# A change to a kernel

A Trainium2 kernel in raw Bass. Each change is traced through the code before it is run; then its result is given, and at the end why.

## The inputs

From the reference program:

~~~python
kernel_name = 'mk_adaln_attn_ffn_d2_seqx_r4_0cb072'
~~~

The reference program's inputs, by name, type and shape:

~~~text
x: float32 [8, 512, 256]
condB_tauraws: float32 [8]
cond_256: float32 [8, 64]
condB_bn2: float32 [8]
cond_1024: float32 [8, 256]
itok_B_0_7: int32 [8]
itok_B_0_6: int32 [8]
L0_cond_tau_ctx: float32 []
L0_cond_Wg: float32 [256, 512]
L0_cond_bg: float32 [256]
L0_cond_Wn1: float32 [64, 256]
L0_cond_bn1: float32 [64]
L0_cond_Wsoma: float32 [256, 256]
L0_cond_bsoma: float32 [256]
L0_cond_Wtemp: float32 [256, 256]
L0_cond_btemp: float32 [256]
L0_cond_Wout: float32 [256, 256]
L0_cond_gamma: float32 [256]
L0_cond_beta: float32 [256]
L0_attn_W_in: float32 [1024, 256]
L0_attn_conv_w: float32 [512, 1, 4]
L0_attn_conv_b: float32 [512]
L0_attn_W_x: float32 [96, 512]
L0_attn_W_dt: float32 [512, 64]
L0_attn_b_dt: float32 [512]
L0_attn_A_raw: float32 [16, 512]
L0_attn_D: float32 [512]
L0_attn_W_out: float32 [256, 512]
L0_cond2_weight: float32 [8, 256, 256]
L0_cond2_bias: float32 [8, 256]
L0_ffn_Wg: float32 [256, 8]
L0_ffn_bg: float32 [8]
L0_ffn_W1: float32 [8, 256, 512]
L0_ffn_b1: float32 [8, 512]
L0_ffn_W2: float32 [8, 512, 256]
L0_ffn_b2: float32 [8, 256]
L1_cond_wi: float32 [1024, 256]
L1_cond_wo: float32 [256, 1024]
L1_cond_common_wi_a: float32 [16, 256]
L1_cond_common_wi_b: float32 [1024, 16]
L1_cond_common_wo_a: float32 [16, 1024]
L1_cond_common_wo_b: float32 [256, 16]
L1_cond_experts_wi_a: float32 [8, 16, 256]
L1_cond_experts_wi_b: float32 [8, 1024, 16]
L1_cond_experts_wo_a: float32 [8, 16, 1024]
L1_cond_experts_wo_b: float32 [8, 256, 16]
L1_attn_Wq: float32 [512, 256]
L1_attn_Wk: float32 [512, 256]
L1_attn_Wv: float32 [2048, 256]
L1_cond2_down_w: float32 [8, 256, 128]
L1_cond2_down_b: float32 [8, 128]
L1_cond2_up_w: float32 [8, 128, 256]
L1_cond2_up_b: float32 [8, 256]
L1_cond2_ln_g: float32 [8, 256]
L1_cond2_ln_b: float32 [8, 256]
L1_ffn_Wg: float32 [256, 32]
L1_ffn_W1: float32 [32, 256, 128]
L1_ffn_W2: float32 [32, 128, 256]
L1_ffn_W3: float32 [32, 256, 128]
L1_ffn_Ws1: float32 [256, 256]
L1_ffn_Ws2: float32 [256, 256]
L1_ffn_Ws3: float32 [256, 256]
~~~

## The kernel

This version passes the check below. Parts that the changes do not touch are left out, as marked.

~~~python
from contextlib import ExitStack
import numpy as np
import concourse.bass as bass
from concourse import mybir
F32 = mybir.dt.float32
BF16 = mybir.dt.bfloat16
I32 = mybir.dt.int32
ALU = mybir.AluOpType
ACT = mybir.ActivationFunctionType
X = mybir.AxisListType.X
P = 128
B = 8
T = 512
TT = T // P
# ... lines 15 to 20 left out
NS = 16
# ... lines 22 to 26 left out
R = 16
NH, RH = 8, 64
E1, K1, H1 = 32, 4, 128
ES = 2
N = B * T
CAP = 4 * (B * T * K1) // E1
EPS = 1e-5
GATE_EPS = 1e-9
TEMP = 5.0
class Mixture:
    def __init__(self, experts, chosen, most):
        self.E, self.K = experts, chosen
        self.cap = most
        self.region = most
        tiles = N * chosen // P + experts
        self.tiles = (tiles + 3) // 4 * 4
        self.spare = experts * most
        self.none = self.spare + self.tiles * P
        self.places = self.none + P
        self.dropped = self.tiles * P
M0 = Mixture(E0, K0, N)
M1 = Mixture(E1, K1, CAP)
class Chain:
    def __init__(self, eng, sem):
        self.eng, self.sem, self.n = eng, sem, 0
    def step(self, ins):
        ins.then_inc(self.sem, 1)
        self.n += 1
    def all_but(self, k):
        if self.n > k:
            self.eng.wait_ge(self.sem, self.n - k)
    def link(self, ins):
        self.step(ins)
        self.eng.wait_ge(self.sem, self.n)
def build(nc, a, out):
    with ExitStack() as ctx:
        uses = {}
        def sb(name, shape, dt=F32, scope=ctx):
            uses[name] = uses.get(name, 0) + 1
            return scope.enter_context(nc.sbuf_tensor(f"{name}_{uses[name]}", shape, dt))
        sems = []
        def sem(name):
            s = ctx.enter_context(nc.semaphore(name))
            sems.append(s)
            return s
        ps = ctx.enter_context(nc.psum_tensor("ps", [P, 8, 512], F32))
        ident = sb("ident", [P, P])
        ones = sb("ones", [P, P])
        mean = sb("mean", [P, P])
        tri = sb("tri", [P, P])
        epst = sb("epst", [P, 1])
        zero_ids = sb("zero_ids", [P, M1.places // P], I32)
        zero_row = sb("zero_row", [1, D])
        off = sb("off", [P, E0 + E1])
        steps = sb("steps", [P, N // P])
# ... lines 82 to 87 stand in the diff
        y = sb("y", [P, DC, T])
        ids = sb("ids", [1, 2], I32)
        tab_e = sb("tab_e", [1, M1.tiles], I32)
        tab_r = sb("tab_r", [1, M1.tiles], I32)
        def dram(name, shape, dt=F32):
            return nc.dram_tensor(name, shape, dt).ap()
        for M, n in ((M0, "0"), (M1, "1")):
            M.rows = dram("rows" + n, [N, D])
            M.list = dram("list" + n, [M.places, 1], I32)
            M.outs = dram("outs" + n, [M.dropped + 1, D])
            M.place = dram("place" + n, [B, P, TT * M.K])
            M.weight = dram("weight" + n, [B, P, TT * M.K])
        x1d = dram("x1d", [B, P, DC, T])
        resd = dram("resd", [B, P, TT, D])
        masks = sem("masks_made")
        scratch = sem("scratch_cleared")
        with nc.Block() as block:
            @block.gpsimd
            def _(pool):
                for t, v in ((epst, EPS), (ones, 1.0), (mean, 1.0 / D), (ident, 0.0), (tri, 1.0), (carry, 0.0),
# ... lines 108 to 114 stand in the diff
                                   base=0, pattern=[[1, P]], channel_multiplier=-1).then_inc(masks, 1)
                small = dict(allow_small_or_imprecise_dtypes=True)
                pool.iota(off[:, 0:E0], pattern=[[M0.region, E0]], base=-1, channel_multiplier=0, **small).then_inc(masks, 1)
                pool.iota(off[:, E0:], pattern=[[M1.region, E1]], base=-1, channel_multiplier=0, **small).then_inc(masks, 1)
                pool.iota(steps[:, :], pattern=[[P, N // P]], base=0, channel_multiplier=0, **small).then_inc(masks, 1)
                pool.iota(tile_no[:, :], pattern=[[1, M1.tiles]], base=0, channel_multiplier=0, **small).then_inc(masks, 1)
                pool.iota(eno[:, :], pattern=[[1, E1]], base=0, channel_multiplier=0, **small).then_inc(masks, 1)
                pool.iota(tok[:, :], pattern=[[P, TT]], base=0, channel_multiplier=1, **small).then_inc(masks, 1)
            @block.sync
            def _(sp):
                sp.wait_ge(masks, 8)
                for M in (M0, M1):
                    sp.dma_start(M.list.rearrange("(p f) o -> p (f o)", p=P),
                                 zero_ids[:, 0:M.places // P]).then_inc(scratch, 16)
                    sp.dma_start(M.outs[M.dropped:M.dropped + 1, :], zero_row[:, :]).then_inc(scratch, 16)
                sp.wait_ge(scratch, 64)
        def load_first(st):
            def sb(name, shape, dt=F32):
                return st.enter_context(nc.sbuf_tensor("w_" + name, shape, dt))
            Wg = sb("Wg", [P, 4, D])
# ... lines 135 to 162 left out
            clear = sem("padding_cleared")
            su = sem("setup_step")
            exps = sem("setup_exps")
            with nc.Block() as block:
                @block.gpsimd
                def _(pool):
                    for t in (Wn2, Wdt, h1, dts, sel):
                        pool.memset(t[:], 0.0).then_inc(clear, 1)
                    for g in range(3):
                        pool.wait_ge(clear, 5 + g)
                        pool.affine_select(out=sel[:, :, :], in_=sel[:, :, :], compare_op=ALU.not_equal, fill=1.0,
                                           base=-32 * g, pattern=[[-1, 2 * NS], [0, P]],
                                           channel_multiplier=1).then_inc(clear, 1)
                @block.sync
                def _(sp):
                    for t, name in loads:
                        sp.dma_start(t if isinstance(t, bass.AP) else t[:], a[name]).then_inc(ld, 16)
                    sp.dma_start(tau[:, 0:NTR], a["tau"].partition_broadcast(P)).then_inc(ld, 16)
                    sp.dma_start(tau[:, NTR:NTR + 1], a["tau_ctx"].partition_broadcast(P)).then_inc(ld, 16)
                    sp.dma_start(bn2[:, :], a["bn2"].partition_broadcast(P)).then_inc(ld, 16)
                    sp.dma_start(bg0[:, :], a["bg0"].partition_broadcast(P)).then_inc(ld, 16)
                    sp.wait_ge(clear, 2)
                    sp.dma_start(Wn2[0:HN, :], a["Wn2"]).then_inc(ld, 16)
                    sp.dma_start(Wdt[0:DTR, :], a["Wdt"]).then_inc(ld, 16)
                    sp.wait_ge(ld, 16 * (len(loads) + 6))
                @block.scalar
                def _(act):
                    act.wait_ge(ld, 16 * (len(loads) + 6))
                    act.wait_ge(exps, 1)
                    act.activation(alpha[:, :], tau[:, :], ACT.Exp).then_inc(exps, 1)
                    act.activation(An[:, :, :], An[:, :, :], ACT.Exp).then_inc(exps, 1)
                    act.wait_ge(exps, 4)
                    act.activation(blend[:, :, :], blend[:, :, :], ACT.Exp).then_inc(exps, 1)
# ... lines 196 to 221 left out
        def load_second(st):
            def sb(name, shape, dt=F32):
                return st.enter_context(nc.sbuf_tensor("w_" + name, shape, dt))
# ... lines 225 to 230 left out
            Wg1 = sb("Wg1", [P, DC, E1])
            Wq = sb("Wq", [P, DC, NH * RH])
            Wk = sb("Wk", [P, DC, NH * RH])
            Wv = sb("Wv", [P, DC, NH * D])
            Wsh = sb("Wsh", [P, ES, 2 * DC * H1 + D])
            low = sb("low", [P, 2, T])
            ld = sem("second_weights_loaded")
            clear = sem("second_padding_cleared")
            with nc.Block() as block:
                @block.gpsimd
# ... lines 241 to 246 stand in the diff
                def _(sp):
                    for t, name in ((wi, "wi"), (wo, "wo"), (Ai[:, :, 0:R], "Aic"), (Ao[:, :, 0:R], "Aoc"), (Wg1, "Wg1"),
                                    (Wq, "Wq"), (Wk, "Wk"), (Wv, "Wv"), (Wsh, "Wsh")):
                        sp.dma_start(t if isinstance(t, bass.AP) else t[:], a[name]).then_inc(ld, 16)
                    sp.wait_ge(clear, 2)
                    sp.dma_start(Bi[0:R, :], a["Bic"]).then_inc(ld, 16)
                    sp.dma_start(Bo[0:R, :], a["Boc"]).then_inc(ld, 16)
                    sp.wait_ge(ld, 16 * 11)
            return wi, wo, Ai, Bi, Ao, Bo, Wg1, Wq, Wk, Wv, Wsh, low
        for M, n in ((M0, "first"), (M1, "second")):
            M.listed = sem(f"tokens_listed_{n}")
# ... lines 258 to 286 left out
        r_pl = sem("route_places_ready")
# ... lines 288 to 307 left out
        def product(pe, dst, pairs, done=None):
            for i, (lhsT, rhs) in enumerate(pairs):
                last = pe.matmul(dst, lhsT, rhs, start=(i == 0), stop=(i == len(pairs) - 1))
            if done is not None:
                last.then_inc(done, 1)
        def choose(dve, ch, gate_exp, logits, probs, tmp, srt, small, E, K):
            def wide(t):
                return t.unsqueeze(2).to_broadcast([P, TT, E])
            ch.link(dve.tensor_reduce(small[:, 0, :], logits, X, ALU.max))
            dve.tensor_tensor(probs, logits, wide(small[:, 0, :]), ALU.subtract).then_inc(gate_exp, 1)
            dve.wait_ge(gate_exp, 2)
            ch.link(dve.tensor_reduce(small[:, 1, :], probs, X, ALU.add))
            ch.link(dve.reciprocal(small[:, 1, :], small[:, 1, :]))
            ch.link(dve.tensor_tensor(probs, probs, wide(small[:, 1, :]), ALU.mult))
            for t in range(TT):
                ch.step(dve.max(srt[:, t, :], probs[:, t, :]))
            ch.all_but(0)
            kth = srt[:, :, K - 1:K].to_broadcast([P, TT, E])
            ch.link(dve.tensor_tensor(tmp[:, 0], probs, kth, ALU.is_gt))
            ch.link(dve.tensor_tensor(tmp[:, 1], probs, kth, ALU.is_equal))
            ch.link(dve.tensor_reduce(small[:, 2, :], tmp[:, 0], X, ALU.add))
            for t in range(TT):
# ... lines 330 to 335 stand in the diff
                soma = sb("soma", [P, DC, T], scope=st)
                wg = sb("wg", [P, DC, T], scope=st)
                gated = sb("gated", [P, DC, T], scope=st)
                mod = sb("mod", [P, NTR, T], scope=st)
                gm = sb("gm", [P, DC, T], scope=st)
                tr = sb("tr", [P, DC, T], scope=st)
                tempo = sb("tempo", [P, DC, T], scope=st)
                tg = sb("tg", [P, DC, T], scope=st)
                sg = sb("sg", [P, DC, T], scope=st)
                sq = sb("sq", [P, DC, T], scope=st)
                std = sb("std", [P, T], scope=st)
# ... lines 347 to 352 stand in the diff
                    @block.tensor
                    def _(pe):
                        pe.wait_ge(c_in, 16)
                        product(pe, ps[0:HN, 0, :], [(Wn1[:, k, :], x[:, k, :]) for k in range(DC)], c_h1)
                        for j in range(DC):
                            product(pe, ps[:, 1 + j, :], [(Wsoma[:, k, j * P:(j + 1) * P], x[:, k, :])
                                                          for k in range(DC)], c_soma)
                        pe.wait_ge(c_ctx, DC)
                        for j in range(DC):
                            product(pe, ps[:, 3 + j, :],
                                    [(Wg[:, k, j * P:(j + 1) * P], x[:, k, :]) for k in range(DC)]
# ... lines 364 to 565 left out
                        def _(act):
                            for n in range(NS):
                                if n >= 2:
                                    act.wait_ge(s_h, n - 1)
                                for j in range(JI):
                                    act.activation(dA[:, n % 2, j, :], dl[:, j, :], ACT.Exp,
                                                   scale=An[:, j, n:n + 1]).then_inc(s_da, 1)
# ... lines 573 to 619 left out
        def finish_choice(dve, ch, tmp, small, E, K):
            ch.link(dve.tensor_scalar(small[:, 2, :], small[:, 2, :], -1.0, float(K), ALU.mult, ALU.add))
            ch.link(dve.tensor_tensor(tmp[:, 2], tmp[:, 2], small[:, 2, :].unsqueeze(2).to_broadcast([P, TT, E]),
# ... lines 623 to 625 left out
        def subject_layer(b):
            with ExitStack() as st:
# ... lines 628 to 630 left out
                with nc.Block() as block:
                    @block.sync
                    def _(sp):
                        sp.dma_start(ids[0:1, 0:1], a["subject"][b]).then_inc(f_id, 16)
                        sp.wait_ge(f_id, 16)
                        subject = sp.value_load(ids[0:1, 0:1], min_val=0, max_val=7)
                        sp.dma_start(ws[:, :], a["Wsub"][subject]).then_inc(f_w, 16)
                        sp.dma_start(x1d[b], x[:, :, :]).then_inc(f_st, 16)
                        sp.wait_ge(f_st, 16)
                    @block.tensor
                    def _(pe):
                        pe.wait_ge(f_w, 16)
                        for j in range(DC):
                            product(pe, ps[:, j, :], [(wsub[:, k, j * P:(j + 1) * P], x[:, k, :]) for k in range(DC)],
                                    f_y)
                    @block.scalar
                    def _(act):
                        for j in range(DC):
                            act.wait_ge(f_y, j + 1)
                            act.activation(y[:, j, :], ps[:, j, :], ACT.Identity, bias=bsub[:, j:j + 1]).then_inc(f_ya, 1)
        def route(b, M, Wr, scale, bias=None, limit=False, renorm=False, shared=None):
            E, K = M.E, M.K
            base = off[:, 0:E0] if M is M0 else off[:, E0:]
            with ExitStack() as st:
                pb = sb("pb", [P, TT, E], scope=st)
                lg = sb("lg", [P, TT, E], scope=st)
                wgt = sb("wgt", [P, TT, E], scope=st)
                tmp = sb("tmp", [P, 3, TT, E], scope=st)
# ... lines 659 to 667 stand in the diff
                    hh = sb("hh", [P, ES, T], scope=st)
                    res = sb("res", [P, TT, D], scope=st)
                with nc.Block() as block:
                    @block.tensor
                    def _(pe):
                        for t in range(TT):
                            product(pe, ps[:, 6, t * E:(t + 1) * E], [(y[:, k, t * P:(t + 1) * P], Wr[:, k, :])
                                                                      for k in range(DC)], r_lg)
                        for t in range(TT):
                            for j in range(DC):
# ... lines 678 to 720 left out
                    def _(dve):
# ... lines 722 to 728 left out
                        choose(dve, ch, r_ex, logits, pb[:, :, :], tmp, srt, small, E, K)
                        finish_choice(dve, ch, tmp, small, E, K)
# ... lines 731 to 737 left out
                        if renorm:
                            ch.link(dve.tensor_reduce(small[:, 3, :], wgt[:, :, :], X, ALU.add))
                            ch.link(dve.tensor_scalar(small[:, 3, :], small[:, 3, :], GATE_EPS, None, ALU.add))
                            ch.link(dve.reciprocal(small[:, 3, :], small[:, 3, :]))
                            ch.link(dve.tensor_tensor(wgt[:, :, :], wgt[:, :, :],
                                                      small[:, 3, :].unsqueeze(2).to_broadcast([P, TT, E]), ALU.mult))
# ... lines 744 to 747 left out
                        ch.step(dve.tensor_tensor(carry[:, 0:E], carry[:, 0:E], ps[:, 7, TT * E:(TT + 1) * E], ALU.add))
                        if limit:
                            ch.link(dve.tensor_scalar(tmp[:, 2], tmp[:, 1], float(M.cap), None, ALU.is_le))
                            ch.link(dve.tensor_tensor(tmp[:, 0], tmp[:, 0], tmp[:, 2], ALU.mult))
                            ch.link(dve.tensor_tensor(wgt[:, :, :], wgt[:, :, :], tmp[:, 2], ALU.mult))
                        ch.link(dve.tensor_tensor(tmp[:, 1], tmp[:, 1], base.unsqueeze(1).to_broadcast([P, TT, E]),
                                                  ALU.add))
                        ch.link(dve.tensor_scalar(tmp[:, 1], tmp[:, 1], -1.0, float(M.none), ALU.mult, ALU.add))
                        ch.link(dve.tensor_tensor(tmp[:, 1], tmp[:, 1], tmp[:, 0], ALU.mult))
                        for t in range(TT):
# ... lines 758 to 765 stand in the diff
                            ch.link(dve.tensor_tensor(tmp[:, 2], tmp[:, 1], srt[:, :, k:k + 1].to_broadcast([P, TT, E]),
                                                      ALU.is_equal))
                            ch.link(dve.tensor_tensor(tmp[:, 2], tmp[:, 2], wgt[:, :, :], ALU.mult))
                            dve.tensor_reduce(pw[:, :, k], tmp[:, 2], X, ALU.add).then_inc(r_pl, 1)
                            dve.wait_ge(r_pl, k + 3)
                        if shared is not None:
                            dve.wait_ge(h_st, 2)
                            for i in range(2):
                                dve.wait_ge(h_dn, 2 * i + 2)
# ... lines 775 to 788 stand in the diff
                        sp.wait_ge(r_rd, 1)
                        sp.dma_start(M.rows.rearrange("(b t p) d -> b p t d", b=B, p=P)[b], rows[:, :, :]).then_inc(r_out, 16)
                        sp.wait_ge(r_pl, 2 + K)
                        sp.dma_start(M.place[b], pl[:, :, :].rearrange("p t k -> p (t k)")).then_inc(r_out, 16)
                        sp.dma_start(M.weight[b], pw[:, :, :].rearrange("p t k -> p (t k)")).then_inc(r_out, 16)
                        if shared is not None:
                            sp.wait_ge(h_acc, 2)
                            sp.dma_start(resd[b], res[:, :, :]).then_inc(r_out, 16)
                        sp.wait_ge(r_out, 16 * (4 if shared is not None else 3))
        def experts(M, wu, wd, wname, biases=None):
            E, NT = M.E, M.tiles
            width = wu.shape[3]
            JK = wd.shape[2]
            with ExitStack() as st:
# ... lines 803 to 807 left out
                idt = sb("idt", [P, 4], I32, scope=st)
                hold = sb("hold", [1, 1], scope=st)
                xg = sb("xg", [P, 4, D], scope=st)
                xT = sb("xT", [P, 2, D], scope=st)
                pre = sb("pre", [P, 2, width], scope=st)
                hd = sb("hd", [P, 2, JK * P], scope=st)
                hT = sb("hT", [P, 2, JK * P], scope=st)
                og = sb("og", [P, 4, D], scope=st)
                with nc.Block() as block:
                    @block.sync
                    def _(sp):
# ... lines 819 to 824 stand in the diff
                        J = M.region // P
                        ch.link(dve.tensor_tensor(cmpn[:, :, :], carry[:, 0:E].unsqueeze(2).to_broadcast([P, E, J]),
                                                  steps[:, 0:J].unsqueeze(1).to_broadcast([P, E, J]), ALU.is_gt))
                        ch.link(dve.tensor_reduce(nt[:, :], cmpn[:, :, :], X, ALU.add))
                        ch.link(dve.tensor_tensor_scan(ends[:, :], nt[:, :], nt[:, :], 0.0, ALU.add, ALU.max))
                        ch.link(dve.tensor_tensor(le[:, :, :], ends[0:1, :].unsqueeze(1).to_broadcast([1, NT, E]),
                                                  tile_no[0:1, 0:NT].unsqueeze(2).to_broadcast([1, NT, E]), ALU.is_le))
                        ch.link(dve.tensor_reduce(ti[:, 0, :], le[:, :, :], X, ALU.add))
                        ch.link(dve.tensor_tensor(le[:, :, :], le[:, :, :],
                                                  nt[0:1, :].unsqueeze(1).to_broadcast([1, NT, E]), ALU.mult))
                        ch.link(dve.tensor_reduce(ti[:, 1, :], le[:, :, :], X, ALU.add))
                        ch.link(dve.tensor_tensor(ti[:, 1, :], tile_no[0:1, 0:NT], ti[:, 1, :], ALU.subtract))
                        ch.link(dve.tensor_scalar(ti[:, 2, :], ti[:, 0, :], float(E), None, ALU.is_equal))
                        ch.link(dve.tensor_scalar(ti[:, 1, :], ti[:, 1, :], float(P), None, ALU.mult))
                        ch.link(dve.scalar_tensor_tensor(out=ti[:, 1, :], in0=ti[:, 0, :], scalar=float(M.region),
                                                         in1=ti[:, 1, :], op0=ALU.mult, op1=ALU.add))
                        ch.link(dve.tensor_tensor(ti[:, 0, :], ti[:, 0, :], ti[:, 2, :], ALU.subtract))
                        ch.step(dve.tensor_scalar(closer[:, 1:E], nt[:, 0:E - 1], float(P), -float(M.region),
# ... lines 843 to 845 left out
                        dve.tensor_copy(tab_r[:, 0:NT], ti[:, 1, :]).then_inc(t_tb, 1)
                def pipeline(eng, last, look, *stages):
# ... lines 848 to 867 left out
                        eng.wait_ge(s, value)
                def reader(eng, table, most):
                    regs = [eng.alloc_register(f"entry_{i}_{E}") for i in range(8)]
                    def look(k, low, high):
                        eng.reg_load(regs[4 + low:4 + high], table[0:1, bass.ds(k + low, high - low)])
                        return {o: eng.snap(regs[4 + o], min_val=0, max_val=most)
                                for o in range(low, high)}
                    return look
                gated = biases is None
                up_read = e_hid if gated else e_pre
# ... lines 878 to 890 stand in the diff
                    def _(pool):
                        def gather(t, r, s, _):
                            pool.wait_ge(e_id[s], r * 16 + 16)
                            reuse(pool, e_tx, t - 3)
                            pool.wait_ge(e_hold, t + 1)
                            pool.tensor_tensor(hold[:, :], hold[:, :], hold[:, :], ALU.mult).then_inc(e_hold, 1)
                            pool.indirect_dma_start(xg[:, s, :], None, M.rows,
                                                    bass.IndirectOffsetOnAxis(idt[:, s:s + 1], 0)).then_inc(M.gathered[s], 16)
                        pool.memset(hold[:, :], 0.0).then_inc(e_hold, 1)
                        pipeline(pool, 0, None, (0, gather))
                    @block.tensor
                    def _(pe):
# ... lines 903 to 925 left out
                        pipeline(pe, 4, reader(pe, tab_e, E - 1), (0, turn_rows), (1, up), (3, turn_hidden), (4, down))
                    @block.scalar
                    def _(act):
# ... lines 929 to 944 left out
                        pipeline(act, 3, None, (0, copy_rows), (1, silu if gated else gelu), (3, copy_hidden))
                    @block.vector
                    def _(dve):
# ... lines 948 to 965 left out
                        pipeline(dve, 4, None if gated else reader(dve, tab_e, E - 1), (1, gate if gated else add_bias), (4, finish))
        def rows_of(dve, ch, M, places, past, shift):
            shape = [P, TT * M.K, M.E]
            base = off[:, 0:E0] if M is M0 else off[:, E0:]
            ch.link(dve.tensor_tensor(past[:, :, :], places.unsqueeze(2).to_broadcast(shape),
                                      base.unsqueeze(1).to_broadcast(shape), ALU.is_gt))
# ... lines 972 to 974 left out
            ch.link(dve.tensor_tensor(shift[:, :], shift[:, :], places, ALU.add))
            ch.link(dve.tensor_scalar(shift[:, :], shift[:, :], float(M.dropped), None, ALU.min))
        def combine_first(b):
            M = M0
            with ExitStack() as st:
                pl = sb("qpl", [P, TT, M.K], scope=st)
                past = sb("qpast", [P, TT * M.K, M.E], scope=st)
                shift = sb("qshift", [P, TT * M.K], scope=st)
                row = sb("qrow", [P, TT, M.K], I32, scope=st)
                pw = sb("qpw", [P, TT, M.K], scope=st)
                rg = sb("qrg", [P, TT, M.K, D], scope=st)
                acc = sb("qacc", [P, TT, D], scope=st)
                with nc.Block() as block:
                    @block.sync
                    def _(sp):
                        sp.dma_start(pl[:, :, :].rearrange("p t k -> p (t k)"), M.place[b]).then_inc(q_pl, 16)
                        sp.dma_start(pw[:, :, :].rearrange("p t k -> p (t k)"), M.weight[b]).then_inc(q_ld, 16)
                        sp.dma_start(x[:, :, :], x1d[b]).then_inc(q_ld, 16)
                        sp.dma_start(ids[0:1, 0:1], a["subject"][b]).then_inc(q_ld, 16)
                    @block.gpsimd
                    def _(pool):
                        pool.wait_ge(q_row, 1)
                        for t in range(TT):
                            for k in range(M.K):
                                pool.indirect_dma_start(rg[:, t, k, :], None, M.outs,
                                                        bass.IndirectOffsetOnAxis(row[:, t, k:k + 1], 0)).then_inc(M.fetched[t], 16)
                    @block.vector
                    def _(dve):
                        ch = Chain(dve, q_st)
                        dve.wait_ge(q_pl, 16)
                        rows_of(dve, ch, M, pl[:, :, :].rearrange("p t k -> p (t k)"), past, shift)
                        dve.tensor_copy(row[:, :, :].rearrange("p t k -> p (t k)"), shift[:, :]).then_inc(q_row, 1)
                        dve.wait_ge(q_ld, 48)
                        for t in range(TT):
                            dve.wait_ge(M.fetched[t], b * (16 * M.K) + 16 * M.K)
                            ch.link(dve.tensor_scalar(acc[:, t, :], rg[:, t, 0, :], pw[:, t, 0:1], None, ALU.mult))
                            dve.scalar_tensor_tensor(out=acc[:, t, :], in0=rg[:, t, 1, :], scalar=pw[:, t, 1:2],
# ... lines 1012 to 1016 left out
                    def _(pe):
                        for t in range(TT):
                            pe.wait_ge(q_acc, t + 1)
                            for j in range(DC):
                                pe.transpose(ps[:, j, t * P:(t + 1) * P], acc[:, t, j * P:(j + 1) * P],
                                             ident[:, :]).then_inc(q_tr, 1)
        def combine_second(b):
            M = M1
            with ExitStack() as st:
                pl = sb("qpl", [P, TT, M.K], scope=st)
                past = sb("qpast", [P, TT * M.K, M.E], scope=st)
                shift = sb("qshift", [P, TT * M.K], scope=st)
                row = sb("qrow", [P, TT, M.K], I32, scope=st)
                pw = sb("qpw", [P, TT, M.K], scope=st)
                rg = sb("qrg", [P, TT, M.K, D], scope=st)
                acc = sb("qacc", [P, TT, D], scope=st)
                with nc.Block() as block:
                    @block.sync
                    def _(sp):
                        sp.dma_start(pl[:, :, :].rearrange("p t k -> p (t k)"), M.place[b]).then_inc(q_pl, 16)
                        sp.dma_start(pw[:, :, :].rearrange("p t k -> p (t k)"), M.weight[b]).then_inc(q_ld, 16)
                        sp.dma_start(acc[:, :, :], resd[b]).then_inc(q_ld, 16)
                        sp.wait_ge(q_acc, TT)
                        sp.dma_start(out.rearrange("b (t p) d -> b p t d", p=P)[b], acc[:, :, :]).then_inc(q_st, 16)
                        sp.wait_ge(q_st, 16)
                    @block.gpsimd
                    def _(pool):
                        pool.wait_ge(q_row, 1)
                        for t in range(TT):
                            for k in range(M.K):
                                pool.indirect_dma_start(rg[:, t, k, :], None, M.outs,
                                                        bass.IndirectOffsetOnAxis(row[:, t, k:k + 1], 0)).then_inc(M.fetched[t], 16)
                    @block.vector
                    def _(dve):
                        ch = Chain(dve, q_tr)
                        dve.wait_ge(q_pl, 16)
                        rows_of(dve, ch, M, pl[:, :, :].rearrange("p t k -> p (t k)"), past, shift)
                        dve.tensor_copy(row[:, :, :].rearrange("p t k -> p (t k)"), shift[:, :]).then_inc(q_row, 1)
                        dve.wait_ge(q_ld, 32)
                        for t in range(TT):
                            dve.wait_ge(M.fetched[t], b * (16 * M.K) + 16 * M.K)
                            for k in range(M.K):
                                ins = dve.scalar_tensor_tensor(out=acc[:, t, :], in0=rg[:, t, k, :],
                                                               scalar=pw[:, t, k:k + 1], in1=acc[:, t, :],
                                                               op0=ALU.mult, op1=ALU.add)
                                if k < M.K - 1:
                                    ch.link(ins)
                                else:
                                    ins.then_inc(q_acc, 1)
        def lora_feed_forward(b):
# ... lines 1067 to 1072 stand in the diff
                        sp.dma_start(Ai[:, :, R:2 * R], a["Aie"][subject]).then_inc(l_w, 16)
                        sp.dma_start(Bi[R:2 * R, :], a["Bie"][subject]).then_inc(l_w, 16)
                        sp.dma_start(Ao[:, :, R:2 * R], a["Aoe"][subject]).then_inc(l_w, 16)
                        sp.dma_start(Bo[R:2 * R, :], a["Boe"][subject]).then_inc(l_w, 16)
                    @block.tensor
                    def _(pe):
                        pe.wait_ge(l_w, 64)
                        product(pe, ps[0:2 * R, 0, :], [(Ai[:, k, :], x[:, k, :]) for k in range(DC)], l_lo)
                        pe.wait_ge(l_lc, 1)
                        for f in range(JF):
                            if f == 7:
# ... lines 1084 to 1113 left out
                    def _(pool):
                        for h in range(NH):
                            o = RH * (1 - h % 2)
                            pool.memset(Qz[o:o + RH, h, :], 0.0).then_inc(a_z, 1)
# ... lines 1118 to 1138 left out
                    def _(act):
                        for h in range(NH):
                            o = RH * (h % 2)
                            act.wait_ge(a_pj, h // 2 + 1)
                            act.activation(Qz[o:o + RH, h, :], ps[o:o + RH, h // 2, :], ACT.Copy).then_inc(a_ea, 1)
                        for i in range(0, 4 * TT, 2):
                            t, n = i // 4, i % 4
                            act.wait_ge(a_pj, NH + i + 1)
                            act.activation(V[:, t, n * 512:(n + 1) * 512], ps[:, i % 8, :], ACT.Copy).then_inc(a_ea, 1)
                    @block.vector
                    def _(dve):
                        for j in range(NH // 2):
                            dve.wait_ge(a_pj, NH // 2 + j + 1)
                            dve.tensor_copy(Kt[:, j, :], ps[:, 4 + j, :]).then_inc(a_ev, 1)
                        for i in range(1, 4 * TT, 2):
                            t, n = i // 4, i % 4
                            dve.wait_ge(a_pj, NH + i + 1)
                            dve.tensor_copy(V[:, t, n * 512:(n + 1) * 512], ps[:, i % 8, :]).then_inc(a_ev, 1)
# ... lines 1157 to 1251 left out
        def adapter(b):
            with ExitStack() as st:
# ... lines 1254 to 1264 left out
                with nc.Block() as block:
                    @block.sync
                    def _(sp):
                        sp.dma_start(ids[0:1, 1:2], a["profile"][b]).then_inc(d_id, 16)
                        sp.wait_ge(d_id, 16)
                        profile = sp.value_load(ids[0:1, 1:2], min_val=0, max_val=7)
                        sp.dma_start(wa[:, :], a["Wad"][profile]).then_inc(d_w, 16)
                    @block.tensor
                    def _(pe):
                        pe.wait_ge(d_w, 16)
                        product(pe, ps[:, 0, :], [(down[:, k, :], x[:, k, :]) for k in range(DC)], d_z)
                        pe.wait_ge(d_za, 1)
                        for j in range(DC):
                            product(pe, ps[:, 1 + j, :], [(up[:, j * P:(j + 1) * P], z[:, :])], d_u)
                        pe.wait_ge(d_y, DC)
                        product(pe, ps[:, 3, :], [(mean[:, :], yy[:, k, :]) for k in range(DC)], d_mn)
                        pe.wait_ge(d_sq, DC)
                        product(pe, ps[:, 4, :], [(mean[:, :], sq[:, k, :]) for k in range(DC)], d_var)
                    @block.scalar
                    def _(act):
                        act.wait_ge(d_z, 1)
                        act.activation(z[:, :], ps[:, 0, :], ACT.Relu, bias=bd).then_inc(d_za, 1)
                        for j in range(DC):
                            act.wait_ge(d_yc, j + 1)
                            act.activation(sq[:, j, :], yc[:, j, :], ACT.Square).then_inc(d_sq, 1)
                        act.wait_ge(d_var, 1)
                        act.activation(sd[:, :], ps[:, 4, :], ACT.Sqrt, bias=epst[:, :]).then_inc(d_sd, 1)
# ... lines 1292 to 1315 left out
                def _(sp):
                    sp.sem_clear(range(sems[loop_sems.start].num, sems[loop_sems.stop - 1].num + 1))
        with ExitStack() as st:
# ... lines 1319 to 1323 left out
            with nc.Fori(0, B) as b:
# ... lines 1325 to 1327 left out
                route(b, M0, Wg0, 1.0 / TEMP, bias=bg0[:, :], renorm=True)
                clear_semaphores()
        with ExitStack() as st:
# ... lines 1331 to 1334 left out
            experts(M0, W0u, W0d, [(W0u[:, :, :, :], a["W0u"]), (W0d[:, :, :, :], a["W0d"]),
# ... lines 1336 to 1339 left out
        with ExitStack() as st:
            wi, wo, Ai, Bi, Ao, Bo, Wg1, Wq, Wk, Wv, Wsh, low = load_second(st)
            with nc.Fori(0, B) as b:
# ... lines 1343 to 1346 left out
                route(b, M1, Wg1, 1.0, limit=True, shared=Wsh)
                clear_semaphores()
        with ExitStack() as st:
            W1u = sb("W1u", [P, E1, DC, 2 * H1], scope=st)
            W1d = sb("W1d", [P, E1, 1, D], scope=st)
            experts(M1, W1u, W1d, [(W1u[:, :, :, :], a["W1u"]), (W1d[:, :, :, :], a["W1d"])])
            clear_semaphores()
        with nc.Fori(0, B) as b:
# ... lines 1355 to 1361 left out
def arrays_of(i):
# ... lines 1363 to 1365 left out
    h = {
        "x": g["x"].transpose(0, 2, 1).reshape(B, DC, P, T).transpose(0, 2, 1, 3),
# ... lines 1368 to 1388 left out
        "subject": g["itok_B_0_7"].reshape(B, 1, 1), "profile": g["itok_B_0_6"].reshape(B, 1, 1),
# ... lines 1390 to 1397 left out
        "W1d": g["L1_ffn_W2"].transpose(1, 0, 2).reshape(P, E1, 1, D),
# ... lines 1399 to 1402 left out
def kernel(**inputs):
# ... lines 1404 to 1409 left out
    out = nc.dram_tensor("out", (B, T, D), F32, kind="ExternalOutput").ap()
# ... lines 1411 to 1413 left out
~~~

## The check

Each version is built for the chip and then run in the instruction-level simulator with its race detector on. The run must end, and the outputs must be finite and agree with the reference within bounds. A version can fail by a data race, a semaphore race, a deadlock, NaN or inf, wrong values, a read of memory that it has not written, or a refusal by the build. The simulator fills memory that was never written with NaN and refuses most reads of bytes that still belong to an earlier tile.

## Change 1, to the kernel above

~~~diff
--- before.py
+++ after.py
@@ -82,6 +82,8 @@
         tile_no = sb("tile_no", [P, M1.tiles])
         eno = sb("eno", [P, E1])
         tok = sb("tok", [P, TT])
+        new_tok = sb("new_tok", [P, TT], I32)
+        new_pl = sb("new_pl", [P, TT, K1], I32)
         closer = sb("closer", [P, E1])
         carry = sb("carry", [P, E1])
         x = sb("x", [P, DC, T])
@@ -108,7 +110,9 @@
                              (zero_row, 0.0)):
                     pool.memset(t[:], v).then_inc(masks, 1)
                 pool.memset(zero_ids[:], 0).then_inc(masks, 1)
-                pool.wait_ge(masks, 8)
+                pool.memset(new_tok[:], 0).then_inc(masks, 1)
+                pool.memset(new_pl[:], M0.none).then_inc(masks, 1)
+                pool.wait_ge(masks, 10)
                 pool.affine_select(out=ident[:, :], in_=ident[:, :], compare_op=ALU.not_equal, fill=1.0,
                                    base=0, pattern=[[-1, P]], channel_multiplier=1).then_inc(masks, 1)
                 pool.affine_select(out=tri[:, :], in_=tri[:, :], compare_op=ALU.is_ge, fill=0.0,
@@ -241,6 +245,7 @@
                 def _(pool):
                     for t in (Bi, Bo, low, carry):
                         pool.memset(t[:], 0.0).then_inc(clear, 1)
+                    pool.memset(new_pl[:], M1.none).then_inc(clear, 1)
                     pool.iota(tok[:, :], pattern=[[P, TT]], base=0, channel_multiplier=1,
                               allow_small_or_imprecise_dtypes=True).then_inc(clear, 1)
                 @block.sync
@@ -330,6 +335,12 @@
                 ch.step(dve.tensor_tensor_scan(tmp[:, 2, t, :], tmp[:, 1, t, :], tmp[:, 1, t, :], 0.0,
                                                ALU.add, ALU.max))
             ch.all_but(0)
+        def list_tokens(pool, M, row):
+            for t in range(TT):
+                for k in range(M.K):
+                    pool.indirect_dma_start(M.list, bass.IndirectOffsetOnAxis(new_pl[:, t, k:k + 1], 0),
+                                            new_tok[:, t:t + 1], None).then_inc(M.listed, 16)
+            pool.wait_ge(M.listed, row * (16 * TT * M.K) + 16 * TT * M.K)
         def conditioner(b):
             with ExitStack() as st:
                 cx = sb("cx", [P, DC, T], scope=st)
@@ -347,6 +358,9 @@
                 rstd = sb("rstd", [P, T], scope=st)
                 MODB = [5, 6, 7, 0]
                 with nc.Block() as block:
+                    @block.gpsimd
+                    def _(pool):
+                        list_tokens(pool, M0, b)
                     @block.sync
                     def _(sp):
                         sp.dma_start(x[:, :, :], a["x"][b]).then_inc(c_in, 16)
@@ -659,9 +673,7 @@
                 srt = sb("srt", [P, TT, 8], scope=st)
                 small = sb("small", [P, 4, TT], scope=st)
                 pl = sb("pl", [P, TT, K], scope=st)
-                pli = sb("pli", [P, TT, K], I32, scope=st)
                 pw = sb("pw", [P, TT, K], scope=st)
-                toki = sb("toki", [P, TT], I32, scope=st)
                 rows = sb("rows", [P, TT, D], scope=st)
                 if shared is not None:
                     si = sb("si", [P, ES, T], scope=st)
@@ -758,8 +770,8 @@
                             ch.step(dve.max(srt[:, t, :], tmp[:, 1, t, :]))
                         ch.all_but(0)
                         ch.link(dve.tensor_scalar(pl[:, :, :], srt[:, :, 0:K], -1.0, float(M.none), ALU.mult, ALU.add))
-                        dve.tensor_copy(toki[:, :], tok[:, :]).then_inc(r_pl, 1)
-                        dve.tensor_copy(pli[:, :, :], pl[:, :, :]).then_inc(r_pl, 1)
+                        dve.tensor_copy(new_tok[:, :], tok[:, :]).then_inc(r_pl, 1)
+                        dve.tensor_copy(new_pl[:, :, 0:K], pl[:, :, :]).then_inc(r_pl, 1)
                         dve.wait_ge(r_pl, 1)
                         ch.step(dve.tensor_scalar(tok[:, :], tok[:, :], float(T), None, ALU.add))
                         for k in range(K):
@@ -775,14 +787,6 @@
                                 dve.tensor_tensor(res[:, 2 * i:2 * i + 2, :], res[:, 2 * i:2 * i + 2, :],
                                                   ps[:, 4 + i, :].rearrange("p (t d) -> p t d", t=2),
                                                   ALU.add).then_inc(h_acc, 1)
-                    @block.gpsimd
-                    def _(pool):
-                        pool.wait_ge(r_pl, 2)
-                        for t in range(TT):
-                            for k in range(K):
-                                pool.indirect_dma_start(M.list, bass.IndirectOffsetOnAxis(pli[:, t, k:k + 1], 0),
-                                                        toki[:, t:t + 1], None).then_inc(M.listed, 16)
-                        pool.wait_ge(M.listed, b * (16 * TT * K) + 16 * TT * K)
                     @block.sync
                     def _(sp):
                         sp.wait_ge(r_ra, 1)
@@ -819,6 +823,9 @@
                         for dst, src in wname:
                             sp.dma_start(dst, src).then_inc(t_ld, 16)
                         sp.wait_ge(t_ld, 16 * len(wname))
+                    @block.gpsimd
+                    def _(pool):
+                        list_tokens(pool, M, B)
                     @block.vector
                     def _(dve):
                         ch = Chain(dve, t_st)
@@ -878,13 +885,14 @@
                 with nc.Block() as block:
                     @block.sync
                     def _(sp):
-                        def load(t, r, s, row):
+                        def load(t, r, s, _):
                             reuse(sp, M.gathered[s], r * 16)
+                            row = sp.value_load(tab_r[0:1, bass.ds(t, 1)], min_val=0, max_val=M.none - P)
                             sp.dma_start(idt[:, s:s + 1], M.list[bass.ds(row, P), :]).then_inc(e_id[s], 16)
                         def store(t, r, s, _):
                             sp.wait_ge(e_od, t + 1)
                             sp.dma_start(M.outs[bass.ds(t * P, P), :], og[:, s, :]).then_inc(e_o[s], 16)
-                        pipeline(sp, 8, reader(sp, tab_r, M.none - P), (0, load), (8, store))
+                        pipeline(sp, 8, None, (0, load), (8, store))
                         for s in range(4):
                             sp.wait_ge(e_o[s], 16 * (NT // 4))
                     @block.gpsimd
@@ -1067,6 +1075,9 @@
             with ExitStack() as st:
                 hid = sb("lhid", [P, JF, T], scope=st)
                 with nc.Block() as block:
+                    @block.gpsimd
+                    def _(pool):
+                        list_tokens(pool, M1, b)
                     @block.sync
                     def _(sp):
                         subject = sp.value_load(ids[0:1, 0:1], min_val=0, max_val=7)
~~~

### Trace

1. Hunks in order.
 - Setup adds `new_tok` [P,TT] and `new_pl` [P,TT,K1], both I32, at outer scope.
 - Setup Pool block: two more memsets on `masks`, and the wait goes from 8 to 10.
 - `load_second`: a memset of `new_pl` to `M1.none` on `clear`.
 - New helper `list_tokens`: scatter into `M.list`, semaphore `M.listed`.
 - `conditioner`: a Pool body calling it with M0 and b.
 - `route`: `pli` and `toki` dropped, DVE copies retargeted, Pool body removed.
 - `experts`, first block: a Pool body calling it with row B.
 - `experts`, second block: `load` reads its row by `value_load` instead of `reader`.
 - `lora_feed_forward`: a Pool body calling it with M1 and b.

2. Space and shapes. The outer scope grows by 4·4 + 4·4·4 = 80 bytes per partition before padding. `route` gives back `pli` and `toki`. Growth is small and the total cannot be formed from the printed lines. With K0 = 2 (`combine_first` uses columns 0 and 1), `new_pl[:, :, 0:K]` is [P,4,2], matching `pl`. With K1 = 4 it is the whole tile.

3. Setup counts. The old memsets are epst, ones, mean, ident, tri, carry, zero_row (7) and zero_ids (8). The new ones bring 10, so `pool.wait_ge(masks, 10)` covers ident and tri before the affine selects. Does SP's unchanged `sp.wait_ge(masks, 8)` still mean zero_ids and zero_row are done? Each Q7 core runs its share in order, and the Trainium skill's GPSIMD page says an instruction completes only when all eight cores are done. So the ninth completion cannot precede the eighth, and value 8 comes from the first eight. SP reads neither new tile. The wait keeps its meaning.

4. `load_second` counts. Bi and Bo remain the first two memsets, so `sp.wait_ge(clear, 2)` still covers them. `new_pl` is filled fifth, after carry. Could the last M0 scatter still be reading `new_pl`? That scatter is in `experts(M0)`, and `list_tokens` ends in a wait for its full count before that block ends, earlier than `load_second`. No overlap remains.

5. First reads of the new names. At row 0 of the first loop, `new_pl` holds M0.none in all columns and `new_tok` holds 0, from setup. At row 0 of the second loop, `new_pl` holds M1.none and `new_tok` the last M0 tokens, 3584 to 4095. All is written memory.

6. Where do those dummy writes land? M1: cap = 4·16384/32 = 2048, spare = 32·2048 = 65536, tiles = 128·4 + 32 = 544 if N·K/P is taken as 4096·4/128 = 512.

7. Correction to step 6: 4096·4/128 is 128, so tiles = 128 + 32 = 160, none = 65536 + 20480 = 86016 and places = 86144. Index 86016 is inside the list. An experts read covers [row, row+128) with row at most `M.none - P` = 85888, so it ends at 86015. The dummy slot is never read. 86016 is exact in fp32, so the memset fill is exact.

8. Dummy duplicates. At row 0 every partition of every scatter writes `list[none]`: 8 DMAs for M0, 16 for M1, unordered among themselves. Can that harm? The Trainium skill's DMA page says a repeated plain-copy index keeps one writer's data; that row is unread. The parking slot is already the destination for over-capacity tokens in `pl = none - ...`, though a run may never have dropped a token. Whether the race detector tracks the actual scattered rows is not settled by the printed lines. This stays the open risk.

9. `M.listed` values. M0: 16·4·2 = 128 per row. Row 0 waits 128, row 4 waits 640, row 7 waits 1024, and `list_tokens(pool, M, B)` waits 8·128 + 128 = 1152. Nine calls of eight DMAs give 72·16 = 1152. M1: 256 per row, row 0 waits 256, row 7 waits 2048, the last 2304 = 9·256. The old code's `b * (16*TT*K)` wait shows that this semaphore is not cleared between rows. Each wait takes the complete count before another row issues, so no other increment can satisfy it.

10. Is each row's data listed once? Row b's route leaves `new_pl` and `new_tok` for row b. They are scattered in row b+1's conditioner or feed-forward, and row 7's in `experts`. Rows 0 to 7 are all listed. `new_tok` is copied before `tok` advances: `dve.wait_ge(r_pl, 1)` precedes the add of T.

11. The removed Pool body took `pool.wait_ge(r_pl, 2)` with it. Who now knows that the copies finished? The first loop trip on DVE waits `r_pl` at 3, and SP waits 2+K, both within that block. The scatter sits in a later block of the next row. In the other direction, `list_tokens` holds Pool until all DMAs have landed, in a block before the next `route` overwrites the tiles. `r_pl` still counts 2+K.

12. List to reader in `experts`. The first block scatters and waits; the second block's SP reads `M.list`. DVE's table building in the first block touches `carry`, `steps` and the `tab_` tables, not the new tiles. Ordered by the wait and the block boundary.

13. `load` with `value_load`. `pipeline(sp, 8, None, ...)` passes an unused fourth argument, as `gather` under `pipeline(pool, 0, None, ...)` does. `tab_r[0:1, bass.ds(t, 1)]` is an I32 cell written by the earlier block's `tab_r[:, 0:NT]` copy; t runs 0 to NT-1, with `M.none - P` the same bound as before. `bass.ds(t * P, P)` in `store` shows t is usable in a dynamic slice. The unrolling in `pipeline` and the register count are left out. The value is loaded just before its DMA, so no lookahead register can go stale.

14. New Pool bodies. The printed parts of the conditioner and feed-forward blocks show no other Pool body; parts are left out. An indirect DMA on Pool with a [P,1] I32 offset and SBUF source is the same form as the removed one. Neither target block's visible lines touch M.list or the new tiles.

15. Weighing. Counts, lifetimes and indices all close on printed lines. The riskiest access is the row-0 scatter to `list[none]`, closed for values by `max_val=M.none - P`; a race report on it is possible but not shown. Next comes the unseen `pipeline` register use. The forecast is a pass.

Verdict before the run: it passes the check (chance of passing: 80 in 100).

### Result

The version failed with a data race.

~~~text
RaceCondition: Single-core race (core 0)
WRITE(list0) without proper synchronization with prior op WRITE(list0) that updates tokens_listed_first to 16, but this WRITE only waited on tokens_listed_first >= 0. Both are SDMA packets (numbered per (queue, engine) ring, over the whole run, in the order their producers registered them): prior is packets on SWDGE queue 0 (qPoolDynamic) engines 0,1,2,3,4,5,6,7,8,9,10,11,12,13,14,15 (#0 on engine 0); current is packets on SWDGE queue 0 (qPoolDynamic) engines 0,1,2,3,4,5,6,7,8,9,10,11,12,13,14,15 (#1 on engine 0): the two DMAs spray these bytes over their engines differently (or the simulator  [cut]
Prior Instruction I-215 :  PL DMACopy out=[dt.int32@list0_set:[[1, 42112], [1, 1]]] in=[dt.int32@new_tok_1_set:[[4, 128], [1, 1]], dt.int32@new_pl_1_set:[[16, 128], [1, 1]], R[Pool_last_index_213]] queue=qPoolDynamic mode=Copy oob_is_err=True cce_op=AluOpType.bypass single_packet=False ant_dge_precooked=False  update:S[tokens_listed_first]+=16
Current Instruction I-218 :  PL DMACopy out=[dt.int32@list0_set:[[1, 42112], [1, 1]]] in=[dt.int32@new_tok_1_set:[[4, 128], [1, 1]], dt.int32@new_pl_1_set+1:[[16, 128], [1, 1]], R[Pool_last_index_216]] queue=qPoolDynamic mode=Copy oob_is_err=True cce_op=AluOpType.bypass single_packet=False ant_dge_precooked=False  update:S[tokens_listed_first]+=16
~~~

## Trying a fix

Step 8 holds the fault: I-215 and I-218 are the first two row-0 scatters, their `new_pl` columns both filled with `M0.none`, and 218 waited only for `tokens_listed_first >= 0`. The message is cut. Both fills need distinct in-list destinations across partitions and columns.

~~~diff
--- before.py
+++ after.py
@@ -112,5 +112,6 @@
                 pool.memset(zero_ids[:], 0).then_inc(masks, 1)
                 pool.memset(new_tok[:], 0).then_inc(masks, 1)
-                pool.memset(new_pl[:], M0.none).then_inc(masks, 1)
+                pool.iota(new_pl[:, :, :], pattern=[[K1, TT], [1, K1]], base=0, channel_multiplier=TT * K1,
+                          allow_small_or_imprecise_dtypes=True).then_inc(masks, 1)
                 pool.wait_ge(masks, 10)
                 pool.affine_select(out=ident[:, :], in_=ident[:, :], compare_op=ALU.not_equal, fill=1.0,
@@ -246,5 +247,6 @@
                     for t in (Bi, Bo, low, carry):
                         pool.memset(t[:], 0.0).then_inc(clear, 1)
-                    pool.memset(new_pl[:], M1.none).then_inc(clear, 1)
+                    pool.iota(new_pl[:, :, :], pattern=[[K1, TT], [1, K1]], base=0, channel_multiplier=TT * K1,
+                              allow_small_or_imprecise_dtypes=True).then_inc(clear, 1)
                     pool.iota(tok[:, :], pattern=[[P, TT]], base=0, channel_multiplier=1,
                               allow_small_or_imprecise_dtypes=True).then_inc(clear, 1)
~~~

Cells 16p + 4t + k are distinct from 0 to 2047, so no two row-0 scatters share one. Row 1 issues only after their full count, and real tokens then overwrite them; any cell left over is padding holding a valid token. Semaphore counts and space stay unchanged. The remaining risks are the three-dimensional integer `iota` and a fault the early stop hid, such as `value_load` inside the partly unprinted `pipeline`. A pass is likely. Chance of passing: 80 in 100.

The patched version passed the check.

The pass confirms that distinct start cells cure the reported overlap between scatters, with the deferral kept and no wait added. The patch gives up the unread parking slot: start writes now land in expert 0's region. The M1 fill was not tested alone, and nothing was run on a chip. In `route` with `limit=True`, dropped pairs still get `M.none`, so two drops could meet there; that is another place to mend.

## Why change 1 failed

The rule is the one on the Trainium skill's DMA page: what orders one DMA's write after another's is the wait on a completion semaphore, not a shared queue. `list_tokens` waits after its whole row, so the scatters within a row need separate destinations. Before the change each chosen M0 pair had its own place, and no scatter ran on a placeholder.

On a chip this overlap would change no output: one writer's data would stay in a word that no tile reads, since tile starts are bounded by `max_val=M.none - P`. The page does ask for unique indices within one DMA, which the 128 equal partitions also broke.

The trace in hindsight. Step 8 reached the place, then argued from the row being unread. That answers wrong values but not a race. The row of the DMA page that it cites is about an index repeated within one DMA, and says nothing that orders separate DMAs. It left open whether the detector tracks the actual rows. The removed Pool body settles that: it issued the same unordered scatters into `M.list`, whose declared output is the whole list, and passed. So scatters do not conflict merely by sharing a target tensor, and the patched version passes with the same unordered scatters once their start cells differ.

Step 15 then closed the row-0 scatter "for values" by a bound on a later read, which orders no two writes, and still forecast a pass. Its claim that the indices all close is false, since the row-0 indices are equal in DMAs with no wait between them. The waits counted in step 9 are correct, but each comes after a whole row, so none separates the DMAs inside it.

To carry over. When a deferred scatter gets a placeholder index for its first trip, check that the placeholders are distinct across all DMAs issued before the next completion wait; a slot nobody reads can still be a write-write race.
